# A change to a kernel

A Trainium2 kernel in Tile for eight cores. Each change is traced through the code before it is run; then its result is given, and at the end why.

## The inputs

From the reference program:

~~~python
kernel_name = 'mk_seq_preln_d1_jaxref_r8_f909ba'
_drawn_inputs = setup_float32
def setup_float32(seed: int=0):
    np.random.seed(seed)
    _w = jnp.asarray
    def _L0_attn_setup():
        import jax, jax.numpy as jnp
        import numpy as np
        D_MODEL = 128
        N_HEADS = 16
        D_K = D_MODEL // N_HEADS
        B, S = (4, 256)
        key = jax.random.key(0)
        ks = jax.random.split(key, 9)
        sc = 1.0 / np.sqrt(D_MODEL)
        return {'x': jax.random.normal(ks[0], (B, S, D_MODEL), dtype=jnp.float32), 'Wq': jax.random.normal(ks[1], (D_MODEL, D_MODEL), dtype=jnp.float32) * sc, 'bq': jax.random.normal(ks[2], (D_MODEL,), dtype=jnp.float32) * 0.02, 'Wk': jax.random.normal(ks[3], (D_MODEL, D_MODEL), dtype=jnp.float32) * sc, 'bk': jax.random.normal(ks[4], (D_MODEL,), dtype=jnp.float32) * 0.02, 'Wv': jax.random.normal(ks[5], (D_MODEL, D_MODEL), dtype=jnp.float32) * sc, 'bv': jax.random.normal(ks[6], (D_MODEL,), dtype=jnp.float32) * 0.02, 'Wo': jax.random.normal(ks[7], (D_MODEL, D_MODEL), dtype=jnp.float32) * sc, 'bo': jax.random.normal(ks[8], (D_MODEL,), dtype=jnp.float32) * 0.02}
    _L0_attn_in = _L0_attn_setup()
    def _L0_ffn_setup():
        import jax, jax.numpy as jnp
        import numpy as np
        B, S, D, F, E = (8, 128, 128, 512, 8)
        EPS = 1e-05
        key = jax.random.key(0)
        ks = jax.random.split(key, 4)
        s = 0.02
        return {'input_features': jax.random.normal(ks[0], (B, S, D), jnp.float32), 'centroids': jax.random.normal(ks[1], (E, D), jnp.float32) * 0.1, 'ln_g': jnp.ones((E, D), jnp.float32), 'ln_b': jnp.zeros((E, D), jnp.float32), 'w1': jax.random.normal(ks[2], (E, D, F), jnp.float32) * s, 'b1': jnp.zeros((E, F), jnp.float32), 'w2': jax.random.normal(ks[3], (E, F, D), jnp.float32) * s, 'b2': jnp.zeros((E, D), jnp.float32)}
    _L0_ffn_in = _L0_ffn_setup()
    _d = {'L0_attn_x': _L0_attn_in['x'], 'L0_attn_Wq': _L0_attn_in['Wq'], 'L0_attn_bq': _L0_attn_in['bq'], 'L0_attn_Wk': _L0_attn_in['Wk'], 'L0_attn_bk': _L0_attn_in['bk'], 'L0_attn_Wv': _L0_attn_in['Wv'], 'L0_attn_bv': _L0_attn_in['bv'], 'L0_attn_Wo': _L0_attn_in['Wo'], 'L0_attn_bo': _L0_attn_in['bo'], 'L0_ffn_centroids': _L0_ffn_in['centroids'], 'L0_ffn_ln_g': _L0_ffn_in['ln_g'], 'L0_ffn_ln_b': _L0_ffn_in['ln_b'], 'L0_ffn_w1': _L0_ffn_in['w1'], 'L0_ffn_b1': _L0_ffn_in['b1'], 'L0_ffn_w2': _L0_ffn_in['w2'], 'L0_ffn_b2': _L0_ffn_in['b2']}
    _x0 = _d['L0_attn_x']
    _d['L0_attn_x'] = jax.random.normal(jax.random.fold_in(jax.random.key(0), 1), (4, 1024, 128), dtype=_x0.dtype)
    del _x0
    return _d
def setup_float32(seed=0):
    import zlib
    import numpy as np
    out = dict(_drawn_inputs(seed))
    spreads = {'L0_ffn_ln_g': (1.0, 0.6),
     'L0_ffn_ln_b': (0.0, 2.0),
     'L0_ffn_b1': (0.0, 0.638),
     'L0_ffn_b2': (0.0, 0.1)}
    factors = {'L0_attn_bq': 21.886, 'L0_attn_bk': 64.0}
    for name, (base, spread) in spreads.items():
        noise = np.random.default_rng([zlib.crc32(name.encode()), seed]).standard_normal(out[name].shape)
        drawn = base * np.exp(spread * noise) if base else spread * noise
        out[name] = jnp.asarray(drawn.astype(out[name].dtype))
    for name, factor in factors.items():
        out[name] = (out[name] * factor).astype(out[name].dtype)
    return out
def setup_inputs():
    return {k: jnp.asarray(v).astype(jnp.bfloat16) for k, v in setup_float32(0).items()}
~~~

## The kernel

This version passes the check below.

~~~python
import math
from concourse import mybir
import concourse.bass as bass
from concourse.masks import make_identity
F32 = mybir.dt.float32
BF = mybir.dt.bfloat16
AF = mybir.ActivationFunctionType
OP = mybir.AluOpType
ET = mybir.EngineType
AX = mybir.AxisListType
EPS = 1e-5
NE = 8
BOUND = 64.0
AVG2 = 0.007826805114746094
ONES2 = 1.0019378662109375
def input_shard_spec():
    return {"L0_attn_x": (("core_a", "core_b"), None, None)}
def kernel(tc, ins, outs):
    nc = tc.nc
    out = outs[0]
    x_in = ins["L0_attn_x"]
    with (
        tc.sbuf_pool(name="cst", bufs=1) as cst,
        tc.sbuf_pool(name="pp", bufs=14) as pp,
        tc.sbuf_pool(name="wk", bufs=2) as wk,
        tc.psum_pool(name="ms", bufs=2) as msp,
    ):
        scm = tc.psum_pool(name="sc", bufs=3)
        scp = scm.__enter__()
        C = lambda shape, dt, name: cst.tile(shape, dt, name=name)
        xt = C([128, 2, 2, 2, 128], BF, "xt")
        xtf = xt[:].rearrange("p a h i d -> p (a h i) d")
        xq = C([128, 2, 2, 128], BF, "xq")
        wraw = {n: C([128, 128], BF, "raw" + n) for n in ("Wq", "Wk", "Wv")}
        brow = C([1, 2, 16, 32], BF, "brow")
        bvb = C([128, 16, 8], BF, "bvb")
        wqp = C([128, 16, 32], BF, "wqp")
        wkp = C([128, 16, 32], BF, "wkp")
        zz = C([128, 512], BF, "zz")
        epst = C([128, 1], F32, "epst")
        eps2 = C([128, 1], F32, "eps2")
        mhalf = C([128, 4], F32, "mhalf")
        inve = C([128, 1], F32, "inve")
        one1 = C([1, 128], BF, "one1")
        ident = C([128, 128], BF, "ident")
        vaug = C([128, 8, 16, 32], BF, "vaug")
        wop = C([128, 4, 128], BF, "wop")
        gbc = C([128, 128], BF, "gbc")
        b1r = C([128, 512], BF, "b1r")
        avg = C([128, 128], BF, "avg")
        w1 = C([128, NE, 512], BF, "w1")
        w2 = C([128, 4, NE, 128], BF, "w2")
        b2bc = C([128, NE, 128], BF, "b2bc")
        iota8 = C([128, 8], F32, "iota8")
        identf = C([128, 128], F32, "identf")
        ident3 = C([128, 128], BF, "ident3")
        lastr = C([128, 1], F32, "lastr")
        selc = C([128, 8, 128], BF, "selc")
        mln = C([128, NE, 128], BF, "mln")
        w1p = C([128, NE, 512], BF, "w1p")
        gT = C([128, 72], F32, "gT")
        gTb = C([128, 8], BF, "gTb")
        xT = C([128, 1024], BF, "xT")
        QT = C([128, 4, 512], BF, "QT")
        KT = C([128, 4, 1024], BF, "KT")
        KTi = KT[:].rearrange("p g (a n) -> p (g a) n", a=2)
        QTi = QT[:].rearrange("p g (t n) -> p (g t) n", t=4)
        Pd = C([128, 4, 4, 512], BF, "Pd")
        bcol = C([128, 8], F32, "bcol")
        xnb = [C([128, 128], BF, f"xnb{i}") for i in range(2)]
        xbt = C([128, 128], BF, "xbt")
        sq = C([128, 4, 1536], BF, "sq")
        blk = C([128, 4], BF, "blk")
        nm2 = C([128, 2], BF, "nm2")
        flag = C([1, 1], mybir.dt.int32, "flag")
        st = C([128, 8, 6], F32, "st")
        mv = C([128, 8, 2], F32, "mv")
        rstd = C([128, 8], F32, "rstd")
        nmr = C([128, 8], F32, "nmr")
        xh = C([128, 8, 128], BF, "xh")
        with tc.manual_schedule():
            half_pe = nc.tensor.partition_id() % 2
            xv = x_in[0].rearrange("(h p a i) d -> a p h (i d)", h=2, a=2, i=2)
            for a in range(2):
                nc.sync.dma_start(out=xt[:, a].rearrange("p h i d -> p h (i d)"), in_=xv[a])
            for n in ("Wk", "Wq"):
                nc.scalar.dma_start(out=wraw[n][:], in_=ins["L0_attn_" + n][:, :])
            nc.scalar.preload_act_table_set("natural_log_exp_and_others")
            nc.vector.memset(zz[:].bitcast(F32), 0.0)
            nc.vector.memset(brow[:].bitcast(F32), 0.0)
            nc.vector.memset(brow[:, 1, :, 8:9], 1.0)
            nc.sync.dma_start(out=brow[:, 1, :, 0:8], in_=ins["L0_attn_bk"][:].rearrange("(o h d) -> o h d", o=1, d=8))
            nc.sync.dma_start(out=brow[:, 0, :, 0:8], in_=ins["L0_attn_bq"][:].rearrange("(o h d) -> o h d", o=1, d=8))
            nc.sync.dma_start(out=wraw["Wv"][:], in_=ins["L0_attn_Wv"][:, :])
            nc.sync.dma_start(out=bvb[:].rearrange("p h d -> p (h d)"), in_=ins["L0_attn_bv"][:].partition_broadcast(128))
            make_identity(nc, ident[:])
            nc.gpsimd.memset(one1[:], 1.0)
            nc.gpsimd.memset(gbc[:], 0.0)
            nc.gpsimd.memset(b1r[:].bitcast(F32), 0.0)
            nc.gpsimd.memset(avg[:].bitcast(F32), AVG2)
            nc.sync.dma_start(out=gbc[0:8, :], in_=ins["L0_ffn_ln_g"][:, :])
            nc.sync.dma_start(out=gbc[32:40, :], in_=ins["L0_ffn_ln_b"][:, :])
            nc.sync.dma_start(out=gbc[64:72, :], in_=ins["L0_ffn_centroids"][:, :])
            nc.sync.dma_start(out=b1r[0:8, :], in_=ins["L0_ffn_b1"][:, :])
            for e in range(0, NE, 2):
                nc.sync.dma_start(out=w1[:, e:e + 2, :], in_=ins["L0_ffn_w1"][e:e + 2, :, :].rearrange("e d f -> d e f"))
            nc.gpsimd.memset(wop[:], 0.0)
            for j in range(4):
                nc.sync.dma_start(
                    out=wop[32 * j:32 * j + 8, :, :],
                    in_=ins["L0_attn_Wo"][:, :].rearrange("(g j d) m -> j d g m", g=4, j=4)[j],
                )
            nc.sync.dma_start(out=wop[8:9, 0, :], in_=ins["L0_attn_bo"][:].rearrange("(o m) -> o m", o=1))
            nc.sync.dma_start(out=b2bc[:].rearrange("p e m -> p (e m)"), in_=ins["L0_ffn_b2"][:, :].rearrange("e m -> (e m)").partition_broadcast(128))
            for f in range(4):
                nc.sync.dma_start(out=w2[:, f], in_=ins["L0_ffn_w2"][:, f * 128:(f + 1) * 128, :].rearrange("e f m -> f e m"))
            nc.gpsimd.memset(vaug[:].bitcast(F32), ONES2)
            nc.gpsimd.memset(mhalf[:], -0.5)
            nc.gpsimd.memset(inve[:], math.exp(-1.0))
            nc.gpsimd.tensor_copy(lastr[:], ident[:, 127:128])
            nc.gpsimd.tensor_scalar(ident3[:], ident[:], lastr[:], None, op0=OP.subtract)
            nc.gpsimd.memset(ident3[:, 127:128], 0.0)
            nc.gpsimd.memset(selc[:].bitcast(F32), 0.0)
            nc.gpsimd.tensor_copy(selc[:, :, 127:128].rearrange("k e o -> k (e o)"), ident[:, 0:8])
            nc.gpsimd.tensor_copy(identf[:], ident[:])
            nc.gpsimd.iota(iota8[:], pattern=[[1, 8]], base=0, channel_multiplier=0, allow_small_or_imprecise_dtypes=True)
            for i in range(2):
                nc.gpsimd.memset(xnb[i][:, 127:128], 1.0)
            nc.gpsimd.memset(blk[:], 0.0)
            for j in range(4):
                nc.gpsimd.memset(blk[32 * j:32 * j + 32, j:j + 1], 1.0)
            half_pool = nc.gpsimd.partition_id() % 2
            nc.gpsimd.tensor_copy(xq[:], xt[:, :, bass.ds(half_pool, 1), :, :].rearrange("p a h i d -> p a (h i) d"))
            nc.vector.memset(epst[:], EPS)
            nc.vector.memset(eps2[:], EPS * EPS)
            nc.vector.memset(wkp[:].bitcast(F32), 0.0)
            nc.vector.memset(wqp[:].bitcast(F32), 0.0)
            nc.vector.memset(xbt[:], 1.0)
            def prep_w(dst, n):
                nc.vector.tensor_copy(dst[:, :, 0:8], wraw[n][:].rearrange("p (h d) -> p h d", d=8))
            def stats(i):
                nc.vector.bn_stats(st[:, i, :], xtf[:, i, :])
            def aggr(i):
                nc.vector.bn_aggr(mv[:, i, :], st[:, i, :])
            def norm(i):
                nc.vector.tensor_scalar(xh[:, i, :], xtf[:, i, :], mv[:, i, 0:1], rstd[:, i:i + 1], op0=OP.subtract, op1=OP.mult)
            warm = msp.tile([128, 512], F32, tag="m", name="warm")
            def spin(n, w=512, warm=warm):
                for _ in range(n):
                    nc.tensor.matmul(warm[:, 0:w], zz[:, 0:128], zz[:, 0:w], start=True, stop=True, skip_group_check=True)
            bp = msp.tile([128, 8], F32, tag="m", name="bp")
            spin(10)
            prep_w(wkp, "Wk")
            stats(0)
            stats(1)
            aggr(0)
            stats(2)
            aggr(1)
            stats(3)
            aggr(2)
            aggr(3)
            nc.scalar.activation(rstd[:, 0:4], mv[:, 0:4, 1], AF.Ln, bias=epst[:])
            nc.scalar.activation(rstd[:, 0:4], rstd[:, 0:4], AF.Exp, scale=-0.5)
            prep_w(wqp, "Wq")
            stats(4)
            stats(5)
            nc.vector.scalar_tensor_tensor(nmr[:, 3:4], mv[:, 3:4, 0], -1.0, rstd[:, 3:4], op0=OP.mult, op1=OP.mult)
            for i in range(3):
                norm(i)
            nc.scalar.activation(xh[:, 3, :], xtf[:, 3, :], AF.Identity, scale=rstd[:, 3:4], bias=nmr[:, 3:4])
            tps = [scp.tile([128, 256], BF, tag="s", name="tp") for _ in range(2)]
            for i in range(4):
                nc.tensor.transpose(tps[i // 2][:, (i % 2) * 128:(i % 2 + 1) * 128], xh[:, i, :], ident[:])
            for i in range(8):
                nc.tensor.matmul(bp[:, i:i + 1], brow[:].rearrange("o a h d -> o (a h d)")[:, i * 128:(i + 1) * 128], one1[:, 0:1], start=(i == 0), stop=True, skip_group_check=True)
            spin(2)
            stats(6)
            nc.vector.tensor_copy(xT[:, 0:256], tps[0][:])
            nc.scalar.copy(xT[:, 256:512], tps[1][:])
            nc.vector.tensor_copy(bcol[:], bp[:])
            stats(7)
            for i in range(4, 8):
                aggr(i)
            nc.scalar.activation(rstd[:, 4:8], mv[:, 4:8, 1], AF.Ln, bias=epst[:])
            nc.scalar.activation(rstd[:, 4:8], rstd[:, 4:8], AF.Exp, scale=-0.5)
            wqf = wqp[:].rearrange("p h d -> p (h d)")
            wkf = wkp[:].rearrange("p h d -> p (h d)")
            xTv = xT[:].rearrange("p (a h n) -> p a h n", a=2, h=2)
            def bias_add(dst, src, b):
                nc.vector.tensor_scalar(dst, src, b, None, op0=OP.add)
            def mm_q(t):
                ps = msp.tile([128, 4, 128], F32, tag="m", name="qps")
                for g in range(4):
                    nc.tensor.matmul(ps[:, g, :], wqf[:, g * 128:(g + 1) * 128], xTv[:, t // 2, bass.ds(half_pe, 1), (t % 2) * 128:(t % 2 + 1) * 128], start=True, stop=True)
                return ps
            def add_q(ps, t, g0):
                nc.vector.tensor_tensor(QT[:, g0:4, t * 128:(t + 1) * 128], ps[:, g0:4, :], bcol[:, g0:4].unsqueeze(2).to_broadcast([128, 4 - g0, 128]), op=OP.add)
            qps = mm_q(0)
            kpp = []
            for i in range(2):
                kps = scp.tile([128, 256], F32, tag="s", name="kps")
                nc.tensor.matmul(kps[:], wkf[:, 0:128], xT[:, i * 256:(i + 1) * 256], start=True, stop=True)
                kpp.append(kps)
            bias_add(QT[:, 0, 0:128], qps[:, 0], bcol[:, 0:1])
            bias_add(KT[:, 0, 0:256], kpp[0][:], bcol[:, 4:5])
            nc.scalar.activation(KT[:, 0, 256:512], kpp[1][:], AF.Identity, bias=bcol[:, 4:5])
            kps1 = msp.tile([128, 512], F32, tag="m", name="kps1")
            nc.tensor.matmul(kps1[:], wkf[:, 128:256], xT[:, 0:512], start=True, stop=True)
            add_q(qps, 0, 1)
            bias_add(KT[:, 1, 0:512], kps1[:], bcol[:, 5:6])
        def proj_q(t):
            add_q(mm_q(t), t, 0)
        def proj_k(g, a):
            ps = msp.tile([128, 512], F32, tag="m", name="kps")
            nc.tensor.matmul(ps[:], wkf[:, g * 128:(g + 1) * 128], xT[:, a * 512:(a + 1) * 512], start=True, stop=True)
            bias_add(KT[:, g, a * 512:(a + 1) * 512], ps[:], bcol[:, 4 + g:5 + g])
        def ln_c():
            for i in range(4, 8):
                norm(i)
            tp = msp.tile([128, 512], BF, tag="m", name="tp")
            for i in range(4):
                nc.tensor.transpose(tp[:, i * 128:(i + 1) * 128], xh[:, 4 + i, :], ident[:])
            nc.vector.tensor_copy(xT[:, 512:1024], tp[:])
        def proj_v(a):
            ps = msp.tile([128, 4, 16, 8], F32, tag="m", name="vps")
            for i in range(4):
                nc.tensor.matmul(ps[:, i].rearrange("p h d -> p (h d)"), xT[:, (a * 4 + i) * 128:(a * 4 + i + 1) * 128], wraw["Wv"][:], start=True, stop=True)
            nc.vector.tensor_tensor(
                vaug[:, a * 4:a * 4 + 4, :, 0:8], ps[:],
                bvb[:].unsqueeze(1).to_broadcast([128, 4, 16, 8]), op=OP.add)
        sc_scale = 1.0 / math.sqrt(8.0)
        order = [(0, g, a) for a in range(2) for g in range(4)]
        order += [(t, g, a) for t in range(1, 4) for g in range(4) for a in range(2)]
        P = {}
        def at_g(ap, g):
            if isinstance(g, int):
                return ap[:, g]
            return ap[:, bass.ds(g, 1)].rearrange("p o n -> p (o n)")
        def score_mm(t, g, a, ss=None):
            if ss is None:
                ss = [scp.tile([128, 2, 512], F32, tag="s", name="s") for _ in range(2)]
            for u in range(4):
                for j in range(4):
                    kt = a * 4 + u
                    nc.tensor.matmul(
                        ss[j // 2][:, j % 2, u * 128:(u + 1) * 128],
                        KT[32 * j:32 * j + 32, g, kt * 128:(kt + 1) * 128],
                        QT[32 * j:32 * j + 32, g, t * 128:(t + 1) * 128],
                        start=True, stop=True,
                    )
            return ss
        def score_exp(ss, dst=None):
            if dst is None:
                dst = [pp.tile([128, 2, 512], BF, tag="p", name="p") for _ in range(2)]
            for s, p in zip(ss, dst):
                nc.scalar.activation(p[:], s[:], AF.Exp, scale=sc_scale)
            return dst
        obs = {}
        cur = {}
        def pv_half(t, g, a, ps=None, v=None):
            if a == 0:
                cur["o"] = msp.tile([128, 128], F32, tag="m", name="o")
            o = cur["o"]
            if ps is None:
                ps = P[(t, g, a)]
            for u in range(4):
                for j in range(4):
                    nc.tensor.matmul(
                        o[32 * j:32 * j + 32, :], vaug[:, a * 4 + u, 4 * g + j, :] if v is None else v[:, a * 4 + u, j, :],
                        ps[j // 2][:, j % 2, u * 128:(u + 1) * 128],
                        start=(a == 0 and u == 0), stop=(a == 1 and u == 3),
                    )
            if a == 1:
                attn_norm(t, g, o[:])
        def pv(t, g):
            pv_half(t, g, 0)
            pv_half(t, g, 1)
        def attn_norm(t, g, o):
            if t not in obs:
                obs[t] = wk.tile([128, 4, 128], BF, tag="ob", name="ob")
            ot = wk.tile([128, 4, 32], F32, tag="ot", name="ot")
            nc.vector.transpose(ot[:].rearrange("p a d -> p (a d)"), o)
            rc = wk.tile([128, 4], F32, tag="rc", name="rc")
            nc.vector.reciprocal(rc[:], ot[:, :, 8])
            on = wk.tile([128, 4, 32], BF, tag="on", name="on")
            nc.vector.tensor_tensor(on[:], ot[:], rc[:].unsqueeze(2).to_broadcast([128, 4, 32]), op=OP.mult)
            nc.vector.transpose(at_g(obs[t][:], g), on[:].rearrange("p a d -> p (a d)"))
        def sq_k(g, a):
            nc.gpsimd.tensor_tensor(sq[:, g, 512 + a * 512:1024 + a * 512], KT[:, g, a * 512:(a + 1) * 512], KT[:, g, a * 512:(a + 1) * 512], op=OP.mult)
        def sq_q(g):
            (nc.gpsimd if g < 2 else nc.vector).tensor_tensor(sq[:, g, 0:512], QT[:, g, :], QT[:, g, :], op=OP.mult)
        def norms_mm():
            ps = msp.tile([128, 48, 4], F32, tag="m", name="nps")
            for i in range(12):
                for g in range(4):
                    nc.tensor.matmul(ps[:, 4 * i + g, :], sq[:, g, i * 128:(i + 1) * 128], blk[:], start=True, stop=True)
            nc.vector.reduce_max(nm2[:, 0:1], ps[:, 0:16, :], axis=AX.XY)
            nc.vector.reduce_max(nm2[:, 1:2], ps[:, 16:48, :], axis=AX.XY)
        def flag_mm():
            ps = msp.tile([1, 2, 128], F32, tag="m", name="fps")
            for i in range(2):
                nc.tensor.matmul(ps[:, i, :], nm2[:, i:i + 1], ident[:], start=True, stop=True)
            fm = wk.tile([1, 2], F32, tag="fm", name="fm")
            nc.vector.reduce_max(fm[:], ps[:], axis=AX.X)
            nc.vector.tensor_scalar(fm[:, 0:1], fm[:, 0:1], fm[:, 1:2], None, op0=OP.mult)
            nc.vector.tensor_scalar(flag[:], fm[:, 0:1], 8.0 * BOUND * BOUND, None, op0=OP.is_gt)
        def vaugi(i):
            return vaug[:, bass.ds((i % 2) * 4, 4), bass.ds((i // 2) * 4, 4), :]
        def stage(i, t, ng):
            q = wk.tile([128, 128], BF, tag="fq", name="fq")
            k = wk.tile([128, 512], BF, tag="fk", name="fk")
            nc.vector.tensor_copy(q[:], QT[:, bass.ds(i // 2, 1), t * 128:(t + 1) * 128].rearrange("p o n -> p (o n)"))
            nc.vector.tensor_copy(k[:], KTi[:, bass.ds(i, 1), :].rearrange("p o n -> p (o n)"))
            return q, k
        def redo(q, k, dst):
            for j in range(4):
                ps = msp.tile([128, 512], F32, tag="m", name="rs")
                for u in range(4):
                    nc.tensor.matmul(ps[:, u * 128:(u + 1) * 128], k[32 * j:32 * j + 32, u * 128:(u + 1) * 128], q[32 * j:32 * j + 32, :], start=True, stop=True)
                nc.scalar.activation(dst(j), ps[:], AF.Exp, scale=sc_scale)
        def guard(n, ahead):
            rv = nc.values_load(flag[0:1, 0:1], min_val=0, max_val=1)
            with tc.If(rv != 0, preferred_fallthrough_block=True):
                mx = wk.tile([128, 16, 4, 2], F32, tag="mx", name="mx")
                with tc.For_i(0, 16) as i:
                    q = wk.tile([128, 128], BF, tag="fq", name="fq")
                    k = wk.tile([128, 1024], BF, tag="fk2", name="fk2")
                    nc.vector.tensor_copy(q[:], QTi[:, bass.ds(i, 1), :].rearrange("p o n -> p (o n)"))
                    nc.vector.tensor_copy(k[:], KT[:, bass.ds(i // 4, 1), :].rearrange("p o n -> p (o n)"))
                    mi = wk.tile([128, 4, 2], F32, tag="mi", name="mi")
                    for j in range(4):
                        for a in range(2):
                            ps = msp.tile([128, 512], F32, tag="m", name="ms")
                            nc.tensor.matmul(ps[:], q[32 * j:32 * j + 32, :], k[32 * j:32 * j + 32, a * 512:(a + 1) * 512], start=True, stop=True)
                            nc.vector.reduce_max(mi[:, j, a:a + 1], ps[:], axis=AX.X)
                    nc.vector.tensor_copy(mx[:, bass.ds(i, 1), :, :].rearrange("p o j a -> p (o j) a"), mi[:])
                mxb = wk.tile([128, 4, 16], F32, tag="mxb", name="mxb")
                nc.vector.reduce_max(mxb[:], mx[:].rearrange("p i j a -> p j i a"), axis=AX.X)
                mxn = wk.tile([128, 64], BF, tag="mxn", name="mxn")
                nc.vector.tensor_scalar(mxn[:], mxb[:].rearrange("p j i -> p (j i)"), -1.0, None, op0=OP.mult)
                tps = msp.tile([64, 128], BF, tag="m", name="mtp")
                nc.tensor.transpose(tps[:], mxn[:], ident[:])
                mT = wk.tile([64, 128], BF, tag="mT", name="mT")
                nc.vector.tensor_copy(mT[:], tps[:])
                for j in range(4):
                    nc.sync.dma_start(out=QT[32 * j + 8:32 * j + 9, :, :].rearrange("o g (t n) -> o (g t) n", t=4), in_=mT[16 * j:16 * j + 16, :])
                osb = wk.tile([128, 4, 2, 128], F32, tag="osb", name="osb")
                osi = osb[:].rearrange("p g a n -> p (g a) n")
                with tc.For_i(0, 8) as i:
                    q, k = stage(i, 0, 8)
                    v = wk.tile([128, 4, 4, 32], BF, tag="fv", name="fv")
                    nc.vector.tensor_copy(v[:], vaugi(i))
                    fp = wk.tile([128, 4, 512], BF, tag="fp", name="fp")
                    redo(q, k, lambda j: fp[:, j, :])
                    o = msp.tile([128, 128], F32, tag="m", name="o")
                    for u in range(4):
                        for j in range(4):
                            nc.tensor.matmul(o[32 * j:32 * j + 32, :], v[:, u, j, :], fp[:, j, u * 128:(u + 1) * 128], start=(u == 0), stop=(u == 3))
                    nc.vector.tensor_copy(osi[:, bass.ds(i, 1), :].rearrange("p o n -> p (o n)"), o[:])
                for g in range(4):
                    nc.vector.tensor_tensor(osb[:, g, 0, :], osb[:, g, 0, :], osb[:, g, 1, :], op=OP.add)
                    attn_norm(0, g, osb[:, g, 0, :])
                with tc.For_i(0, n) as i:
                    q, k = stage(i, 1, n)
                    fp = wk.tile([128, 4, 512], BF, tag="fp", name="fp")
                    redo(q, k, lambda j: fp[:, j, :])
                    nc.vector.tensor_copy(Pd[:, bass.ds(i, 1), :, :].rearrange("p o j n -> p (o j) n"), fp[:])
                score_mm(*ahead[0], ahead[1])
        def setup_slices():
            def s_gbc():
                ps = msp.tile([128, 128], BF, tag="m", name="gps")
                nc.tensor.transpose(ps[:], gbc[:], ident[:])
                nc.vector.tensor_copy(gT[:], ps[:, 0:72])
                nc.vector.tensor_copy(gTb[:], ps[:, 0:8])
                nc.gpsimd.tensor_tensor(mln[:], ident3[:].unsqueeze(1).to_broadcast([128, NE, 128]), gTb[:].unsqueeze(2).to_broadcast([128, NE, 128]), op=OP.mult)
                nc.gpsimd.tensor_copy(mln[:, :, 127:128].rearrange("p e o -> p (e o)"), gT[:, 32:40])
            yield s_gbc
            for e in range(NE):
                def s_w(e=e):
                    ps = msp.tile([128, 512], F32, tag="m", name="w1ps")
                    nc.tensor.matmul(ps[:], mln[:, e, :], w1[:, e, :], start=True, stop=False)
                    nc.tensor.matmul(ps[:], selc[:, e, :], b1r[:], start=False, stop=True)
                    nc.vector.tensor_copy(w1p[:, e, :], ps[:])
                yield s_w
        evp = [cst.tile([128, 8, 2, 128], BF, name=f"every{a}") for a in range(2)]
        mine = [cst.tile([128, 128], BF, name=f"mine{t}") for t in range(4)]
        tlp = []
        class Post:
            def __init__(self, t, cc, tail=False):
                self.t, self.cc, self.tail = t, cc, tail
            def ps(self, shape, dt, name):
                if self.tail:
                    return tlp[0].tile(shape, dt, tag="t", name=name)
                return msp.tile(shape, dt, tag="m", name=name)
            def outp(self):
                t = self.t
                ps = self.ps([128, 128], F32, "ops")
                for g in range(4):
                    nc.tensor.matmul(ps[:], obs[t][:, g, :], wop[:, g, :], start=(g == 0), stop=(g == 3))
                x1 = wk.tile([128, 128], F32, tag="x1", name="x1")
                nc.vector.tensor_tensor(x1[:], ps[:], xq[:, t // 2, t % 2, :], op=OP.add)
                s6 = wk.tile([128, 6], F32, tag="s6", name="s6")
                nc.vector.bn_stats(s6[:], x1[:])
                m2 = wk.tile([128, 2], F32, tag="m2", name="m2")
                nc.vector.bn_aggr(m2[:], s6[:])
                ve = wk.tile([128, 2], F32, tag="ve", name="ve")
                if self.tail:
                    lv = wk.tile([128, 2], F32, tag="lv", name="lv")
                    r2 = wk.tile([128, 2], F32, tag="r2", name="r2")
                    nc.scalar.activation(lv[:, 1:2], m2[:, 1:2], AF.Ln, scale=1.0 + EPS, bias=eps2[:])
                    nc.scalar.activation(r2[:, 1:2], lv[:, 1:2], AF.Exp, scale=-0.5)
                    nc.scalar.activation(lv[:, 0:1], m2[:, 1:2], AF.Ln, bias=epst[:])
                    nc.scalar.activation(r2[:, 0:1], lv[:, 0:1], AF.Exp, scale=-0.5)
                    xn = wk.tile([128, 128], F32, tag="xn", name="xn")
                    nc.vector.tensor_scalar(xn[:], x1[:], m2[:, 0:1], r2[:, 1:2], op0=OP.subtract, op1=OP.mult)
                nc.vector.tensor_scalar(ve[:, 0:1], m2[:, 1:2], EPS, None, op0=OP.add)
                nc.vector.tensor_scalar(ve[:, 1:2], m2[:, 1:2], 1.0 + EPS, EPS * EPS, op0=OP.mult, op1=OP.add)
                if not self.tail:
                    r2 = wk.tile([128, 2], F32, tag="r2", name="r2")
                    nc.gpsimd.tensor_tensor(r2[:], ve[:], mhalf[:, 0:2], op=OP.pow)
                    xn = wk.tile([128, 128], F32, tag="xn", name="xn")
                    nc.vector.tensor_scalar(xn[:], x1[:], m2[:, 0:1], r2[:, 1:2], op0=OP.subtract, op1=OP.mult)
                xb = xnb[t % 2]
                if not self.tail:
                    nc.gpsimd.tensor_copy(xb[:, 0:127], xn[:, 0:127])
                rho = wk.tile([128, 1], F32, tag="rho", name="rho")
                nc.vector.scalar_tensor_tensor(rho[:], ve[:, 1:2], r2[:, 0:1], r2[:, 1:2], op0=OP.mult, op1=OP.mult)
                xs = wk.tile([128, 128], F32, tag="xs", name="xs")
                ab = wk.tile([128, 2], F32, tag="ab", name="ab")
                nc.vector.tensor_scalar(ab[:, 0:1], r2[:, 0:1], 1.0, None, op0=OP.add)
                nc.vector.scalar_tensor_tensor(ab[:, 1:2], m2[:, 0:1], -1.0, r2[:, 0:1], op0=OP.mult, op1=OP.mult)
                nc.gpsimd.tensor_scalar(xs[:], x1[:], ab[:, 0:1], ab[:, 1:2], op0=OP.mult, op1=OP.add)
                self.xn, self.xs, self.rho, self.xb = xn, xs, rho, xb
            def tr(self):
                if self.tail:
                    ps = self.ps([128, 128], F32, "xbps")
                    nc.tensor.transpose(ps[:], self.xn[:], identf[:])
                    nc.scalar.copy(xbt[0:127, :], ps[0:127, :])
                ps = self.ps([128, 128], F32, "xnps")
                nc.tensor.transpose(ps[:], self.xn[:], identf[:])
                xnf = wk.tile([128, 128], F32, tag="xnf", name="xnf")
                nc.vector.tensor_copy(xnf[:], ps[:])
                self.xnf = xnf
            def route(self):
                t = self.t
                ps = self.ps([128, 8], F32, "afps")
                nc.tensor.matmul(ps[:], self.xnf[:], gT[:, 64:72], start=True, stop=True)
                af = wk.tile([128, 8], F32, tag="af", name="af")
                nc.vector.tensor_copy(af[:], ps[:])
                m8 = wk.tile([128, 8], F32, tag="m8", name="m8")
                i8 = wk.tile([128, 8], mybir.dt.uint32, tag="i8", name="i8")
                nc.vector.max_with_indices(out_max=m8[:], out_indices=i8[:], in_=af[:])
                i0 = wk.tile([128, 1], F32, tag="i0", name="i0")
                nc.vector.tensor_copy(i0[:], i8[:, 0:1])
                oh = wk.tile([128, 8], BF, tag="oh", name="oh")
                nc.vector.tensor_scalar(oh[:], iota8[:], i0[:], None, op0=OP.is_equal)
                if not self.tail:
                    dm = wk.tile([128, NE, 128], BF, tag="dm", name="dm")
                    nc.gpsimd.tensor_tensor(dm[:], ident[:].unsqueeze(1).to_broadcast([128, NE, 128]), oh[:].unsqueeze(2).to_broadcast([128, NE, 128]), op=OP.mult)
                    self.dm = dm
                z = wk.tile([128, 1], F32, tag="z", name="z")
                nc.vector.tensor_scalar(z[:], m8[:, 0:1], self.rho[:], -80.0, op0=OP.mult, op1=OP.max)
                ez = wk.tile([128, 1], F32, tag="ez", name="ez")
                if self.tail:
                    nc.scalar.activation(ez[:], z[:], AF.Exp, scale=-1.0)
                else:
                    nc.gpsimd.tensor_tensor(ez[:], inve[:], z[:], op=OP.pow)
                nc.vector.tensor_scalar(ez[:], ez[:], 1.0, None, op0=OP.add)
                nc.vector.reciprocal(ez[:], ez[:])
                am = wk.tile([128, 8], F32, tag="am", name="am")
                nc.vector.tensor_scalar(am[:], oh[:], ez[:], None, op0=OP.mult)
                self.am = am
                if self.tail:
                    return
                bt = wk.tile([128, NE, 128], F32, tag="bt", name="bt")
                nc.gpsimd.tensor_tensor(bt[:], b2bc[:], am[:].unsqueeze(2).to_broadcast([128, NE, 128]), op=OP.mult)
                nc.gpsimd.tensor_add(bt[:, 0:4, :], bt[:, 0:4, :], bt[:, 4:8, :])
                nc.gpsimd.tensor_add(bt[:, 0:2, :], bt[:, 0:2, :], bt[:, 2:4, :])
                nc.gpsimd.tensor_add(bt[:, 0, :], bt[:, 0, :], bt[:, 1, :])
                nc.gpsimd.tensor_add(self.xs[:], self.xs[:], bt[:, 0, :])
            def xm(self, q):
                if q == 0:
                    self.xmt = wk.tile([128, NE, 128], BF, tag="xm", name="xm")
                    self.ht = wk.tile([128, 4, 128], BF, tag="ht", name="ht")
                ps = self.ps([128, 4, 128], F32, "xmps")
                nc.tensor.matmul(ps[:], self.xb[:], self.dm[:, 4 * q:4 * q + 4, :], start=True, stop=True)
                (nc.scalar.copy if self.tail else nc.vector.tensor_copy)(self.xmt[:, 4 * q:4 * q + 4, :], ps[:])
            def h(self, f, n=1):
                ps = self.ps([128, n, 128], F32, "hps")
                for i in range(n):
                    for e in range(NE):
                        nc.tensor.matmul(ps[:, i, :], w1p[:, e, (f + i) * 128:(f + i + 1) * 128], self.xmt[:, e, :], start=(e == 0), stop=(e == NE - 1))
                if self.tail:
                    nc.scalar.activation(self.ht[:, f:f + n, :], ps[:], AF.Relu)
                else:
                    nc.vector.tensor_scalar(self.ht[:, f:f + n, :], ps[:], 0.0, None, op0=OP.max)
            def hh(self, q):
                self.h(2 * q, 2)
            def y(self, q, n=2):
                ps = self.ps([128, n, 128], F32, "yps")
                for f in range(4):
                    nc.tensor.matmul(ps[:], self.ht[:, f, :], w2[:, f, 2 * q:2 * q + n, :], start=(f == 0), stop=(f == 3))
                if not self.tail:
                    self.comb(ps, 2 * q, n)
                    return
                yt = wk.tile([128, n, 128], F32, tag="yt", name="yt")
                for i in range(n):
                    e = 2 * q + i
                    nc.scalar.activation(yt[:, i, :], ps[:, i, :], AF.Copy, scale=self.am[:, e:e + 1])
                if q == 0:
                    nc.gpsimd.tensor_add(yt[:, 0, :], yt[:, 0, :], self.xs[:])
                    self.yt = yt
                    return
                nc.gpsimd.tensor_add(self.yt[:], self.yt[:], yt[:])
                if q == 3:
                    nc.gpsimd.tensor_add(mine[self.t][:], self.yt[:, 0, :], self.yt[:, 1, :])
                    self.send()
            def yy(self, q):
                self.y(2 * q, 4)
            def comb(self, ps, e0, n):
                for i in range(n):
                    e = e0 + i
                    dst = mine[self.t] if e == NE - 1 else self.xs
                    nc.vector.scalar_tensor_tensor(dst[:], ps[:, i, :], self.am[:, e:e + 1], self.xs[:], op0=OP.mult, op1=OP.add)
                if e0 + n == NE:
                    self.send()
            def send(self):
                cc, t = self.cc, self.t
                ev = evp[t // 2]
                cc.remote_dma_broadcast_einops(ev[:, :, t % 2, :], mine[t][:], remote_sem=cc.sems[t], repeat="R p f -> S p R f")
                if t % 2 == 1:
                    for i in (t - 1, t):
                        cc.wait_inc(cc.sems[i], 16, acquire=[ev[:, :, i % 2, :]])
                    nc.sync.dma_start(out=oview[:, 0:4, t - 1:t + 1, :], in_=ev[:, 0:4])
                    (nc.scalar if t == 3 else nc.sync).dma_start(out=oview[:, 4:8, t - 1:t + 1, :], in_=ev[:, 4:8])
            def dense(self, p2):
                hts = {}
                def hd(e):
                    ps = self.ps([128, 4, 128], F32, "hps")
                    for f in range(4):
                        nc.tensor.matmul(ps[:, f, :], w1p[:, e, f * 128:(f + 1) * 128], xbt[:], start=True, stop=True)
                    ht = wk.tile([128, 4, 128], BF, tag=f"hd{e}", name="hd")
                    if e in (2, 4):
                        nc.vector.tensor_scalar(ht[:], ps[:], 0.0, None, op0=OP.max)
                    else:
                        nc.scalar.activation(ht[:], ps[:], AF.Relu)
                    hts[e] = ht
                def yd(e0, n):
                    ps = self.ps([128, n, 128], F32, "yps")
                    nc.tensor.matmul(ps[:], avg[:], b2bc[:, e0:e0 + n, :], start=True, stop=False, skip_group_check=True)
                    for i in range(n):
                        e = e0 + i
                        for f in range(4):
                            nc.tensor.matmul(ps[:, i, :], hts[e][:, f, :], w2[:, f, e, :], start=False, stop=(f == 3), skip_group_check=True)
                    for i in range(n):
                        e = e0 + i
                        if e == 1:
                            nc.vector.tensor_scalar(acc[1][:], ps[:, i, :], self.am[:, e:e + 1], None, op0=OP.mult)
                        else:
                            nc.vector.scalar_tensor_tensor(acc[e % 2][:], ps[:, i, :], self.am[:, e:e + 1], acc[e % 2][:], op0=OP.mult, op1=OP.add)
                    if e0 + n == NE:
                        nc.vector.tensor_tensor(mine[self.t][:], acc[0][:], acc[1][:], op=OP.add)
                        self.send()
                acc = [self.xs, wk.tile([128, 128], F32, tag="acc1", name="acc1")]
                for e in range(5):
                    hd(e)
                p2.y(2)
                hd(5)
                hd(6)
                p2.y(3)
                hd(7)
                yd(0, 2)
                yd(2, 2)
                yd(4, 2)
                yd(6, 1)
                yd(7, 1)
        oview = out[:, :, :].rearrange("b (h p t) d -> p (b h) t d", h=2, t=4)
        with tc.collective(replica_groups=[list(range(8))], shared_outs=[e[:] for e in evp], sems=4) as cc:
            with tc.manual_schedule(engines={ET.PE, ET.Activation}):
                todo = {k: [] for k in range(0, 40)}
                def at(k, *fns):
                    todo[k].extend(fns)
                L = lambda f, *a: (lambda: f(*a))
                at(0, L(proj_k, 2, 0), L(sq_k, 0, 0), L(sq_k, 1, 0))
                at(1, L(proj_k, 3, 0), L(sq_k, 2, 0))
                at(2, ln_c, L(sq_k, 3, 0))
                at(3, L(proj_k, 0, 1), L(proj_k, 1, 1), L(sq_k, 0, 1), L(sq_k, 1, 1))
                at(4, L(proj_k, 2, 1), L(proj_k, 3, 1), L(sq_k, 2, 1), L(sq_k, 3, 1))
                sl = list(setup_slices())
                at(5, L(proj_v, 0), L(proj_v, 1))
                at(6, L(proj_q, 1), L(proj_q, 2), sl[0])
                at(7, L(proj_q, 3), *[L(sq_q, g) for g in range(4)])
                at(9, norms_mm)
                at(10, flag_mm)
                GUARD = 11
                for g in range(4):
                    todo[6 + g].insert(0, L(pv, 0, g))
                    for t in range(1, 4):
                        todo[8 * t + 2 * g + 3].insert(0, L(pv, t, g))
                posts = [Post(t, cc) for t in range(3)] + [Post(3, cc, True)]
                def place(b, plan):
                    for k, names in plan.items():
                        for nm in names.split():
                            p, nm = posts[int(nm[0])], nm[1:]
                            f = getattr(p, nm.rstrip("0123456789"))
                            at(b + k, L(f, int(nm[-1])) if nm[-1].isdigit() else f)
                for e, k in enumerate([8, 9, 10, 11, 12, 13, 14, 15]):
                    at(k, sl[1 + e])
                place(0, {11: "0outp", 13: "0tr", 14: "0route", 16: "0xm0", 17: "0xm1",
                          18: "0hh0 1outp", 20: "0hh1 1tr", 21: "1route", 22: "0yy0", 23: "1xm0", 24: "0yy1 1xm1",
                          25: "1h0", 26: "2outp 1h1", 27: "1h2", 28: "2tr 1h3 2route", 29: "1y0", 30: "1y1 1y2", 31: "1y3"})
                S = {}
                def tick(k):
                    if k not in S:
                        S[k] = score_mm(*order[k])
                    dst = [Pd[:, k - 8, 2 * i:2 * i + 2, :] for i in range(2)] if 8 <= k <= GUARD else None
                    P[order[k]] = score_exp(S[k], dst)
                    if k == GUARD:
                        S[k + 1] = score_mm(*order[k + 1])
                        spin(3, 512, msp.tile([128, 512], F32, tag="m", name="warm"))
                        guard(k - 7, (order[k + 1], S[k + 1]))
                    for fn in todo[k]:
                        fn()
                with tc.manual_schedule(engines={ET.DVE}):
                    for k in range(0, 6):
                        tick(k)
                for k in range(6, 32):
                    tick(k)
            p2, p3 = posts[2], posts[3]
            scm.__exit__(None, None, None)
            with tc.psum_pool(name="tl", bufs=6) as tl, tc.manual_schedule(engines={ET.PE}):
                tlp.append(tl)
                p2.tail = True
                pv_half(3, 3, 0)
                pv_half(3, 3, 1)
                p2.xm(0)
                p2.xm(1)
                p3.outp()
                for f in range(4):
                    p2.h(f)
                p2.y(0)
                p3.tr()
                p2.y(1)
                p3.route()
                p3.dense(p2)
~~~

## The check

Each version is built for the chip and then run in the instruction-level simulator with its race detector on. The run must end, and the outputs must be finite and agree with the reference within bounds. A version can fail by a data race, a semaphore race, a deadlock, NaN or inf, wrong values, a read of memory that it has not written, or a refusal by the build. The simulator fills memory that was never written with NaN and refuses most reads of bytes that still belong to an earlier tile. Tile gives a tile its slot at its first write; tiles of one tag take their slots in the order in which the code first writes them, while other ready work may be reordered; a deadlock over slots is found when the kernel is built. The race detector takes semaphore waits and drains, with what follows from them, as order. Queue order serves between TensorE's matmuls and transposes, except in the row-tile case below; on another engine it does not order a compute instruction's write after an earlier compute instruction's read, whatever the distance. It also counts as data races, when nothing orders them, two engines on one PSUM bank and 32-partition quadrant, reads included; two matmuls from different row tiles of one tiling mode into one bank and quadrant; and two Pool instructions in which different Q7 cores both read or both write the same 16 partitions, the cores being counted from each operand's start partition. A wait on an engine's compute instruction covers its earlier compute instructions. Most reads of SBUF or PSUM bytes last written under another tensor's name are refused, padding included.

## Change 1, to the kernel above

~~~diff
--- before.py
+++ after.py
@@ -23,6 +23,7 @@
         tc.sbuf_pool(name="cst", bufs=1) as cst,
         tc.sbuf_pool(name="pp", bufs=14) as pp,
         tc.sbuf_pool(name="wk", bufs=2) as wk,
+        tc.sbuf_pool(name="on", bufs=1) as on,
         tc.psum_pool(name="ms", bufs=2) as msp,
     ):
         scm = tc.psum_pool(name="sc", bufs=3)
@@ -65,7 +66,7 @@
         KT = C([128, 4, 1024], BF, "KT")
         KTi = KT[:].rearrange("p g (a n) -> p (g a) n", a=2)
         QTi = QT[:].rearrange("p g (t n) -> p (g t) n", t=4)
-        Pd = C([128, 4, 4, 512], BF, "Pd")
+        Pd = C([128, 5, 4, 512], BF, "Pd")
         bcol = C([128, 8], F32, "bcol")
         xnb = [C([128, 128], BF, f"xnb{i}") for i in range(2)]
         xbt = C([128, 128], BF, "xbt")
@@ -282,9 +283,9 @@
             nc.vector.transpose(ot[:].rearrange("p a d -> p (a d)"), o)
             rc = wk.tile([128, 4], F32, tag="rc", name="rc")
             nc.vector.reciprocal(rc[:], ot[:, :, 8])
-            on = wk.tile([128, 4, 32], BF, tag="on", name="on")
-            nc.vector.tensor_tensor(on[:], ot[:], rc[:].unsqueeze(2).to_broadcast([128, 4, 32]), op=OP.mult)
-            nc.vector.transpose(at_g(obs[t][:], g), on[:].rearrange("p a d -> p (a d)"))
+            onr = wk.tile([128, 4, 32], BF, tag="on", name="on")
+            nc.vector.tensor_tensor(onr[:], ot[:], rc[:].unsqueeze(2).to_broadcast([128, 4, 32]), op=OP.mult)
+            nc.vector.transpose(at_g(obs[t][:], g), onr[:].rearrange("p a d -> p (a d)"))
         def sq_k(g, a):
             nc.gpsimd.tensor_tensor(sq[:, g, 512 + a * 512:1024 + a * 512], KT[:, g, a * 512:(a + 1) * 512], KT[:, g, a * 512:(a + 1) * 512], op=OP.mult)
         def sq_q(g):
@@ -307,8 +308,8 @@
         def vaugi(i):
             return vaug[:, bass.ds((i % 2) * 4, 4), bass.ds((i // 2) * 4, 4), :]
         def stage(i, t, ng):
-            q = wk.tile([128, 128], BF, tag="fq", name="fq")
-            k = wk.tile([128, 512], BF, tag="fk", name="fk")
+            q = on.tile([128, 128], BF, tag="fq", name="fq")
+            k = on.tile([128, 512], BF, tag="fk", name="fk")
             nc.vector.tensor_copy(q[:], QT[:, bass.ds(i // 2, 1), t * 128:(t + 1) * 128].rearrange("p o n -> p (o n)"))
             nc.vector.tensor_copy(k[:], KTi[:, bass.ds(i, 1), :].rearrange("p o n -> p (o n)"))
             return q, k
@@ -321,36 +322,36 @@
         def guard(n, ahead):
             rv = nc.values_load(flag[0:1, 0:1], min_val=0, max_val=1)
             with tc.If(rv != 0, preferred_fallthrough_block=True):
-                mx = wk.tile([128, 16, 4, 2], F32, tag="mx", name="mx")
+                mx = on.tile([128, 16, 4, 2], F32, tag="mx", name="mx")
                 with tc.For_i(0, 16) as i:
-                    q = wk.tile([128, 128], BF, tag="fq", name="fq")
-                    k = wk.tile([128, 1024], BF, tag="fk2", name="fk2")
+                    q = on.tile([128, 128], BF, tag="fq", name="fq")
+                    k = on.tile([128, 1024], BF, tag="fk2", name="fk2")
                     nc.vector.tensor_copy(q[:], QTi[:, bass.ds(i, 1), :].rearrange("p o n -> p (o n)"))
                     nc.vector.tensor_copy(k[:], KT[:, bass.ds(i // 4, 1), :].rearrange("p o n -> p (o n)"))
-                    mi = wk.tile([128, 4, 2], F32, tag="mi", name="mi")
+                    mi = on.tile([128, 4, 2], F32, tag="mi", name="mi")
                     for j in range(4):
                         for a in range(2):
                             ps = msp.tile([128, 512], F32, tag="m", name="ms")
                             nc.tensor.matmul(ps[:], q[32 * j:32 * j + 32, :], k[32 * j:32 * j + 32, a * 512:(a + 1) * 512], start=True, stop=True)
                             nc.vector.reduce_max(mi[:, j, a:a + 1], ps[:], axis=AX.X)
                     nc.vector.tensor_copy(mx[:, bass.ds(i, 1), :, :].rearrange("p o j a -> p (o j) a"), mi[:])
-                mxb = wk.tile([128, 4, 16], F32, tag="mxb", name="mxb")
+                mxb = on.tile([128, 4, 16], F32, tag="mxb", name="mxb")
                 nc.vector.reduce_max(mxb[:], mx[:].rearrange("p i j a -> p j i a"), axis=AX.X)
-                mxn = wk.tile([128, 64], BF, tag="mxn", name="mxn")
+                mxn = on.tile([128, 64], BF, tag="mxn", name="mxn")
                 nc.vector.tensor_scalar(mxn[:], mxb[:].rearrange("p j i -> p (j i)"), -1.0, None, op0=OP.mult)
                 tps = msp.tile([64, 128], BF, tag="m", name="mtp")
                 nc.tensor.transpose(tps[:], mxn[:], ident[:])
-                mT = wk.tile([64, 128], BF, tag="mT", name="mT")
+                mT = on.tile([64, 128], BF, tag="mT", name="mT")
                 nc.vector.tensor_copy(mT[:], tps[:])
                 for j in range(4):
                     nc.sync.dma_start(out=QT[32 * j + 8:32 * j + 9, :, :].rearrange("o g (t n) -> o (g t) n", t=4), in_=mT[16 * j:16 * j + 16, :])
-                osb = wk.tile([128, 4, 2, 128], F32, tag="osb", name="osb")
+                osb = on.tile([128, 4, 2, 128], F32, tag="osb", name="osb")
                 osi = osb[:].rearrange("p g a n -> p (g a) n")
                 with tc.For_i(0, 8) as i:
                     q, k = stage(i, 0, 8)
-                    v = wk.tile([128, 4, 4, 32], BF, tag="fv", name="fv")
+                    v = on.tile([128, 4, 4, 32], BF, tag="fv", name="fv")
                     nc.vector.tensor_copy(v[:], vaugi(i))
-                    fp = wk.tile([128, 4, 512], BF, tag="fp", name="fp")
+                    fp = on.tile([128, 4, 512], BF, tag="fp", name="fp")
                     redo(q, k, lambda j: fp[:, j, :])
                     o = msp.tile([128, 128], F32, tag="m", name="o")
                     for u in range(4):
@@ -362,7 +363,7 @@
                     attn_norm(0, g, osb[:, g, 0, :])
                 with tc.For_i(0, n) as i:
                     q, k = stage(i, 1, n)
-                    fp = wk.tile([128, 4, 512], BF, tag="fp", name="fp")
+                    fp = on.tile([128, 4, 512], BF, tag="fp", name="fp")
                     redo(q, k, lambda j: fp[:, j, :])
                     nc.vector.tensor_copy(Pd[:, bass.ds(i, 1), :, :].rearrange("p o j n -> p (o j) n"), fp[:])
                 score_mm(*ahead[0], ahead[1])
@@ -539,7 +540,7 @@
                     ps = self.ps([128, 4, 128], F32, "hps")
                     for f in range(4):
                         nc.tensor.matmul(ps[:, f, :], w1p[:, e, f * 128:(f + 1) * 128], xbt[:], start=True, stop=True)
-                    ht = wk.tile([128, 4, 128], BF, tag=f"hd{e}", name="hd")
+                    ht = on.tile([128, 4, 128], BF, tag=f"hd{e}", name="hd")
                     if e in (2, 4):
                         nc.vector.tensor_scalar(ht[:], ps[:], 0.0, None, op0=OP.max)
                     else:
@@ -561,7 +562,7 @@
                     if e0 + n == NE:
                         nc.vector.tensor_tensor(mine[self.t][:], acc[0][:], acc[1][:], op=OP.add)
                         self.send()
-                acc = [self.xs, wk.tile([128, 128], F32, tag="acc1", name="acc1")]
+                acc = [self.xs, on.tile([128, 128], F32, tag="acc1", name="acc1")]
                 for e in range(5):
                     hd(e)
                 p2.y(2)
@@ -592,11 +593,11 @@
                 at(7, L(proj_q, 3), *[L(sq_q, g) for g in range(4)])
                 at(9, norms_mm)
                 at(10, flag_mm)
-                GUARD = 11
+                GUARD = 12
                 for g in range(4):
                     todo[6 + g].insert(0, L(pv, 0, g))
                     for t in range(1, 4):
-                        todo[8 * t + 2 * g + 3].insert(0, L(pv, t, g))
+                        todo[8 * t + 2 * g + 3 + (t == 1 and g == 0)].insert(0, L(pv, t, g))
                 posts = [Post(t, cc) for t in range(3)] + [Post(3, cc, True)]
                 def place(b, plan):
                     for k, names in plan.items():
@@ -606,7 +607,7 @@
                             at(b + k, L(f, int(nm[-1])) if nm[-1].isdigit() else f)
                 for e, k in enumerate([8, 9, 10, 11, 12, 13, 14, 15]):
                     at(k, sl[1 + e])
-                place(0, {11: "0outp", 13: "0tr", 14: "0route", 16: "0xm0", 17: "0xm1",
+                place(0, {12: "0outp", 14: "0tr", 15: "0route", 17: "0xm0 0xm1",
                           18: "0hh0 1outp", 20: "0hh1 1tr", 21: "1route", 22: "0yy0", 23: "1xm0", 24: "0yy1 1xm1",
                           25: "1h0", 26: "2outp 1h1", 27: "1h2", 28: "2tr 1h3 2route", 29: "1y0", 30: "1y1 1y2", 31: "1y3"})
                 S = {}
@@ -617,7 +618,6 @@
                     P[order[k]] = score_exp(S[k], dst)
                     if k == GUARD:
                         S[k + 1] = score_mm(*order[k + 1])
-                        spin(3, 512, msp.tile([128, 512], F32, tag="m", name="warm"))
                         guard(k - 7, (order[k + 1], S[k + 1]))
                     for fn in todo[k]:
                         fn()
~~~

### Trace

1. The hunks, in order.
- A new SBUF pool `on` with `bufs=1`, opened between `wk` and `msp`.
- `Pd` goes from `[128, 4, 4, 512]` to `[128, 5, 4, 512]` BF.
- In `attn_norm` the local `on` becomes `onr`, still from `wk`, tag "on".
- In `stage`, `fq` and `fk` move from two slots to one.
- In `guard`, `mx`, `fq`, `fk2`, `mi`, `mxb`, `mxn`, `mT`, `osb`, `fv` and both `fp` move likewise.
- In `dense`, `hd0`..`hd7` and `acc1` move likewise.
- `GUARD` goes from 11 to 12, and `pv(1, 0)` goes from `todo[11]` to `todo[12]`.
- Post 0 shifts: outp 12, tr 14, route 15, both xm at 17.
- The `spin(3, ...)` before `guard`, with its "m" tile `warm`, is removed.

2. Names. Does any function still bind `on` locally and so hide the pool? The only such binding was in `attn_norm`. Its three uses (declaration, `tensor_tensor` output, `transpose` input) all read `onr` now. `stage`, `guard` and `dense` find `on` as a closure of `kernel`, bound in the outer `with`. The string tag "on" belongs to `wk` and is not a Python name.

3. Space. `Pd` adds 4·512·2 = 4096 bytes per partition. Second slots dropped from `wk` include `osb` 4096, `fp` 4096, `fk2` 2048, and `hd*` 8·1024 = 8192. The total falls, so the SBUF fit cannot get worse. PSUM pools are unchanged: `sc` has 3 tiles of 4 KiB, six banks, and `ms` two banks.

4. Does `Pd` match the ticks? `order[8..12]` is (1,0,0), (1,0,1), (1,1,0), (1,1,1), (1,2,0). In `tick`, `8 <= k <= GUARD` gives `Pd[:, k - 8]`, indices 0 to 4, with five rows present. Each `dst` is two slices `[128, 2, 512]`, so `ps[j // 2][:, j % 2, ...]` in `pv_half` still indexes properly. Tick 13, (1,2,1), takes `pp` tiles. `pv(1, 2)` then mixes a `Pd` half with a `pp` half, which is harmless because `P` is keyed per (t, g, a).

5. Does the guard redo exactly what was already exponentiated? `guard(k - 7, ...)` passes n = 5. At i = 0, `QT[:, 0]` and `KTi[:, 0]` give (g0, a0). At i = 2 they give g1, a0. At i = 4, `i // 2` is 2 and `KTi` index 4 is g2, a0, which equals `order[12]`. The write `Pd[:, bass.ds(i, 1)]` reaches index 4, within bounds. Ticks 0 to 7 (t = 0) are redone through `osb`. `order[13]` is recomputed by `score_mm(*ahead[0], ahead[1])`, and `tick(13)` finds `S[13]` already present. No tick is left out, whether or not the flag is set.

6. Could something consume old data before the guard? `pv(1, 0)` reads `Pd` rows 0 and 1. Its key is 8 + 0 + 3 + True = 12, and `guard` runs before `for fn in todo[k]` in that tick. `pv(1, 1)` is at 13, `pv(1, 2)` at 15 and `pv(1, 3)` at 17. The guard rewrites `obs[0]` through `attn_norm(0, ...)`, and its reader `0outp` was at 11, which would now precede the guard. The plan moves it to 12, and `todo[12]` is pv(1,0), `sl[5]`, 0outp. Closed by `place(0, {12: "0outp"`. `flag_mm` at 10 still precedes `values_load`.

7. One slot per tag: are two tiles of one tag ever alive together? `fq` is written in loop 1, then by `stage` in loops 2 and 3. Inside an iteration it is read by that iteration's matmuls only. `fk` and `fk2` are different tags. `fp` in loop 2 is last read by the `o` matmuls, and in loop 3 by the copy to `Pd`; neither is read after its loop. `mi` is copied to `mx` at the end of each trip. `mx`, `mxb`, `mxn`, `mT` and `osb` have one tile each, since `guard` is called once.

8. Can a trip overwrite a single-slot tile still being read? Trip 0 of loop 1 has DVE copy `q` and `k`, eight matmuls, and eight `reduce_max`. Trip 1 writes `q` again; the loop's default back edge drains all engines, and `For_i` is used without staggered sync. From loop 1 to loop 2, the new `fq` waits for the release of the old one. A cycle would need an old tile's reader queued behind the new write. The readers are all earlier in code order, so none forms.

9. `dense` runs once, from `p3`. Tags `hd{e}` with e = 0..7 each hold one tile, read by `yd` much later; distinct tags keep all eight alive. `acc1` is first written at e = 1 by `tensor_scalar`, then accumulated for odd e. It is never read before that write, because e = 0 uses `acc[0]`, which is `self.xs`.

10. The removed `spin`. Its tile `warm` was never read. Which bank user now comes before the guard's first "m" tile? It is a `w1ps`, from `sl[3]` in `todo[10]` or `sl[4]` in `todo[11]`, evacuated by `nc.vector.tensor_copy(w1p...)`. The first guard matmul uses rows 0 to 31, another tiling mode than the full-height `w1ps` matmuls, though both start at partition 0. The Trainium skill's PSUM page says matmuls from different row tiles must not reach one bank at once. Here the slot is handed over only after the DVE read, which itself waits on the PE write. A reading step, here ScalarE's `activation`, likewise separates j and j + 2 in `redo`. In the rerun of `score_mm`, each j keeps its own 2 KiB bank, so the row tile per bank stays the same.

11. Post 0's later schedule. `"0xm0 0xm1".split()` gives two calls, q = 0 creating `xmt` and `ht`, then q = 1. `todo[17]` is pv(1,3), xm(0), xm(1), which is three "m" tiles on two slots. The third waits for the evacuation of `o` by `nc.vector.transpose`, which depends only on work earlier in code order. `dm` comes from `route` at 15 on GpSimd, ahead of xm. `hh(0)` at 18 reads the complete `xmt`.

12. Do the two-slot `wk` tiles still rotate? `xs` of post 0 lives from 12 to 24 and post 1's from 18, while post 2 asks at 26, after `0yy1`. `am` of post 0 ends at 24, and post 2 asks at 28. `dm` of post 0 ends at 17, and post 2 asks at 28. `obs[2]` is first written in `pv(2, 0)` at 19, after `0outp` at 12. `xnb[0]` is rewritten at 26, long after xm.

13. The `pp` pool. Ticks 0 to 6 take 14 tiles, and tick 7 needs those freed by `pv(0, 0)` in `todo[6]`. Tick 12 now takes none, so pressure only falls. `pv(1, 0)` frees no `pp` tile, so delaying it costs nothing there.

14. Weighing. No fault was found. The riskiest new access is the fifth row of `Pd`, written at tick 12 and again in the guard's last loop. It is closed by the `[128, 5, 4, 512]` shape together with `guard(k - 7, ...)`. Next is the `obs[0]` read, closed by placing `0outp` at 12. A remaining doubt is unseen builder behaviour over single-slot tiles inside the `If` and its loops. The forecast is that this version passes.

Verdict before the run: it passes the check (chance of passing: 88 in 100).

### Result

The version passed the check.

## Why change 1 passed

A near version read memory that it had not written, or went out of bounds:

~~~text
concourse.bass_interp.WorkerFailure: Worker process crashed during simulation: 1 (exit code 1), 2 (exit code 1), 3 (exit code 1), 4 (exit code 1), 5 (exit code 1), 6 (exit code 1), 7 (exit code 1), 8 (exit code 1)
Worker 1 raised RuntimeError: Attempt to read data for sbuf tensor xm_1473 (id: 162) accessed memory that's uninitialized
(The other workers' errors are in this exception's `raised`, and on stderr.)
~~~

From that version to this one:

~~~diff
--- before.py
+++ after.py
@@ -608,5 +608,5 @@
                 for e, k in enumerate([8, 9, 10, 11, 12, 13, 14, 15]):
                     at(k, sl[1 + e])
-                place(0, {12: "0outp", 14: "0tr", 15: "0route", 17: "0xm0", 18: "0xm1",
+                place(0, {12: "0outp", 14: "0tr", 15: "0route", 17: "0xm0 0xm1",
                           18: "0hh0 1outp", 20: "0hh1 1tr", 21: "1route", 22: "0yy0", 23: "1xm0", 24: "0yy1 1xm1",
                           25: "1h0", 26: "2outp 1h1", 27: "1h2", 28: "2tr 1h3 2route", 29: "1y0", 30: "1y1 1y2", 31: "1y3"})
~~~

The place that could most easily break is post 0's second routing half. `xm(q)` fills only `self.xmt[:, 4 * q:4 * q + 4, :]`: q = 0 allocates the tile and writes experts 0 to 3, q = 1 writes experts 4 to 7. `h` then reads `self.xmt[:, e, :]` for all eight. The entry `17: "0xm0 0xm1"` keeps this right, because `place` splits it into two calls and both stand before `18: "0hh0 1outp"`.

The near version wrote `17: "0xm0", 18: "0xm1"` while the next printed line of the same dict literal opens with `18: "0hh0 1outp"`. In a Python dict literal a repeated key keeps only its last value, so "0xm1" vanished silently. `xm(1)` of post 0 was never called and half the tile stayed unwritten. The message fits: sbuf tensor `xm_1473`, "accessed memory that's uninitialized". It names no reader. Likely that is post 0's first `h` matmul with e = 4 in `hh(0)`, since posts 1 and 2 still get both halves.

The deciding rule, one value per dict key, comes from the code's language; the refusal of unwritten bytes comes from the message. The rest of the shift also holds: with `GUARD = 12`, `12: "0outp"` reads `obs[0]` only after `guard` may have rewritten it.

On a chip. No chip run of this version is shown, and a pass in the simulator leaves that open.

The trace in hindsight. The forecast was right. Step 11 decided it: it expands `"0xm0 0xm1".split()` into two calls and lets "hh(0) at 18" read "the complete `xmt`". It did not test the dict literal for repeated keys, the slip that broke the near version; here the keys of the `place` call, 12, 14, 15, 17, 18, 20 and onward, are all distinct. Step 6 correctly closes the other move, `0outp` after the guard. The doubt in step 14 over single-slot tiles inside the `If` and its loops is settled for the build; the run does not show whether the flag was set, so the guard's body may be not run.

To carry over. When steps in a schedule kept as a dict literal are moved to new ticks, check every key for a repeat over all its lines, then confirm that each half of a tile written by separate calls is still called before the first full read.
